# A change to a kernel

A Trainium2 kernel in raw Bass. Each change is traced through the code before it is run; then its result is given, and at the end why.

## The inputs

From the reference program:

~~~python
kernel_name = 'mk_xattn_ffn_d2_seqx_r8_1f18a5'
~~~

The reference program's inputs, by name, type and shape:

~~~text
x: float32 [8, 128, 128]
ctx_768: float32 [8, 128, 96]
L0_xattn_Wq: float32 [128, 128]
L0_xattn_bq: float32 [128]
L0_xattn_Wkv: float32 [256, 96]
L0_xattn_bkv: float32 [256]
L0_xattn_Wo: float32 [128, 128]
L0_xattn_bo: float32 [128]
L0_ffn_router_w: float32 [8, 128]
L0_ffn_expert_fc: float32 [8, 128, 512]
L0_ffn_expert_proj: float32 [8, 128, 512]
L1_xattn_Wq: float32 [128, 128]
L1_xattn_bq: float32 [128]
L1_xattn_Wk: float32 [96, 128]
L1_xattn_bk: float32 [128]
L1_xattn_Wv: float32 [96, 128]
L1_xattn_bv: float32 [128]
L1_xattn_Wo: float32 [128, 128]
L1_xattn_bo: float32 [128]
L1_ffn_Wg: float32 [128, 8]
L1_ffn_bg: float32 [8]
L1_ffn_W1: float32 [8, 128, 256]
L1_ffn_b1: float32 [8, 256]
L1_ffn_W2: float32 [8, 256, 128]
L1_ffn_b2: float32 [8, 128]
~~~

## The kernel

This version passes the check below. Parts that the changes do not touch are left out, as marked.

~~~python
import concourse.bass as bass
from concourse import mybir
from contextlib import ExitStack
import math
B, L, D = 8, 128, 128
M, DC = 128, 96
H, DH = 16, 8
E = 8
F0, F1 = 4 * D, 2 * D
N = B * L
P = 128
C0, C1 = F0 // P, F1 // P
HB = B // 2
# ... lines 14 to 16 left out
SCALE = float(DH) ** -0.5
# ... lines 18 to 23 left out
TRR = 4
FLOOR = 2.0 ** -96
# ... lines 26 to 32 stand in the diff
def columns(sizes):
    at, out = 0, {}
# ... lines 35 to 38 left out
A_AT, A_N = columns(A_COLS)
R_AT, R_N = columns(R_COLS)
def build(nc, x_in, ctx_in, wa_in, wr_in, fc_in, proj_in, w1_in, w2_in, b2_in, out):
# ... lines 42 to 47 left out
    with ctx:
        def sb(name, shape, dt=fp32):
            return ctx.enter_context(nc.sbuf_tensor(name, shape, dt))
        def sem(name):
            return ctx.enter_context(nc.semaphore(name))
        ident = sb("ident", [P, P])
        ones_bf = sb("ones_bf", [P, P], bf16)
        ones = sb("ones", [P, P])
        before = sb("before", [P, P], bf16)
        shift_row = sb("shift_row", [P, 1])
        first_use = sb("first_use", [P, 1])
        bk4 = sb("bk4", [P, 4])
        zero_rows = sb("zero_rows", [H, N // 2])
        minus_half = sb("minus_half", [P, B])
        rank_down = sb("rank_down", [P, E])
        earlier = sb("earlier", [P, E, E, HB])
# ... lines 64 to 67 left out
        ctxT = sb("ctxT", [DC, B * M])
        fc = sb("fc", [P, E, F0])
# ... lines 70 to 73 left out
        def wcol(layer, name):
            if layer == 0 and name in A_AT:
                lo, hi = A_AT[name]
                return wa[:, lo:hi]
            lo, hi = R_AT[name + str(layer) if name in ("wo", "bo") else name]
            return wr[:, lo:hi]
        xr = sb("xr", [P, B, D])
        xn = sb("xn", [P, B, D + 1])
        xT = sb("xT", [P, N])
        q4 = sb("q4", [P, 4, N])
        k4 = sb("k4", [P, 4, N])
# ... lines 85 to 98 left out
        qk_sums = sb("qk_sums", [P, 7])
# ... lines 100 to 112 left out
        base = sb("base", [P, 2, E])
# ... lines 114 to 125 left out
        dense = work[:, 0:2048].rearrange("p (i n) -> p i n", i=4)
# ... lines 127 to 134 left out
        ps = ctx.enter_context(nc.psum_tensor("ps", [P, 8, 512], fp32))
        s_wa, s_wq, s_wr = sem("s_wa"), sem("s_wq"), sem("s_wr")
        s_x = [sem(f"s_x{h}") for h in range(2)]
        s_ctx = [sem(f"s_ctx{h}") for h in range(2)]
        s_fc, s_b2, s_zero = sem("s_fc"), sem("s_b2"), sem("s_zero")
        s_w12 = [sem(f"s_w12_{e}") for e in range(E)]
        scattered = [sem(f"scattered{h}") for h in range(2)]
        pool_const = sem("pool_const")
        dve_const = sem("dve_const")
# ... lines 144 to 150 stand in the diff
        k_ps, k_sb, v_ps, v_sb, q_ps, q_sb = (sem(n) for n in ("k_ps", "k_sb", "v_ps", "v_sb", "q_ps", "q_sb"))
        guard_in, guard_cnt, guard_tot, guard_sb, nan_known, ot_guarded = (
            sem(n) for n in ("guard_in", "guard_cnt", "guard_tot", "guard_sb", "nan_known", "ot_guarded"))
        s_ps, s_top, top_clip, m_ps, m_sb = (sem(n) for n in ("s_ps", "s_top", "top_clip", "m_ps", "m_sb"))
        t_row = [sem(f"t_row{i}") for i in range(TRR)]
        st_ps, p_clamp = sem("st_ps"), sem("p_clamp")
        o_ps, o_sb, t_ps, att_sb, a_ps, ot_sb, y_ps = (
            sem(n) for n in ("o_ps", "o_sb", "t_ps", "att_sb", "a_ps", "ot_sb", "y_ps"))
        lg_ps, oh_rdy, cum_ps, slot_rdy, eid_rdy = (
            sem(n) for n in ("lg_ps", "oh_rdy", "cum_ps", "slot_rdy", "eid_rdy"))
        xsT_ps, xsT_sb, fc_rdy, h_ps, h_relu, h_sq, yt_ps, yt_sb = (
            sem(n) for n in ("xsT_ps", "xsT_sb", "fc_rdy", "h_ps", "h_relu", "h_sq", "yt_ps", "yt_sb"))
        lg1_ps, lg1_sub, lg1_exp, gates_rdy, b2_added = (
            sem(n) for n in ("lg1_ps", "lg1_sub", "lg1_exp", "gates_rdy", "b2_added"))
        up_ps, hT_rdy, dn_ps, x_exp = (sem(n) for n in ("up_ps", "hT_rdy", "dn_ps", "x_exp"))
        s_out = sem("s_out")
        xs_in = [[sem(f"xs_in{h}_{i}") for i in range(len(XS_PARTS))] for h in range(2)]
        b_done = sem("b_done")
        y_out = [[sem(f"y_out{h}_{i}") for i in range(YR)] for h in range(2)]
        tok_rdy, tok_base = sem("tok_rdy"), sem("tok_base")
        gathered = [sem(f"gathered{h}") for h in range(2)]
        CONSTS = 7
# ... lines 173 to 178 left out
        O_DONE.update({16: 5, 18: 6, 20: 7})
        O_T = {2 * b + 8: b for b in range(5)}
# ... lines 181 to 189 stand in the diff
        LN_BANK = [[4, 4], [1, 2], [0, None], [0, 6]]
        LG_BANK = (1, 7)
        B2_STEP = {0: ((0, 0),), 1: ((0, 1),), 2: ((0, 2),), 7: ((0, 3), (0, 4)), 8: ((0, 5), (0, 6)), 9: ((0, 7), (1, 0)),
                   10: ((1, 1), (1, 2)), 11: ((1, 3), (1, 4)), 12: ((1, 5), (1, 6)), 13: ((1, 7),)}
        B2_DONE = lambda idx: sum(len(B2_STEP.get(i, ())) for i in range(idx + 1))
# ... lines 195 to 198 left out
        RING = [{}, {}]
        for layer in range(2):
            for n in range(STEPS):
                m = n - LAG
                if layer == 1 and n == 7:
                    for i in range(4, 8):
                        RING[1]["q", i] = len(RING[1])
                if 0 <= m < 2 * B:
# ... lines 207 to 215 stand in the diff
        ring_no = lambda layer, what: len(RING[0]) * layer + RING[layer][what] + 1
        XT_NO = lambda k, half: 2 * k + half + 1 - (k == 3)
        block = ctx.enter_context(nc.Block())
        @block.sync
        def _(sp):
            sp.dma_start(ctxT[:, 0:512], ctx_in[:, 0:512]).then_inc(s_ctx[0], 16)
            sp.dma_start(wa[:, 0:A_FIRST], wa_in[:, 0:A_FIRST]).then_inc(s_wa, 16)
            sp.dma_start(xr[:, HB:B, :], x_in.rearrange("(b t) d -> t b d", t=L)[:, HB:B, :]).then_inc(s_x[1], 16)
# ... lines 224 to 259 stand in the diff
            sp.wait_ge(zero_rdy, 1)
            sp.dma_start(q4[DH:P:32, :, 0:N // 2], zero_rows[:]).then_inc(q_zeroed, 16)
            def slots_in(h):
                sp.wait_ge(scattered[h], 16 * HB)
                for i, (lo, hi) in enumerate(XS_PARTS):
                    sp.dma_start(xs[:, HT * h + lo:HT * h + hi, :],
                                 slots_x[h].rearrange("(t p) d -> p t d", p=P)[:, lo:hi, :]).then_inc(xs_in[h][i], 16)
            def outputs_in(h):
                for i in range(YR):
                    sp.wait_ge(y_out[h][i], 16 * ((HT + YR - 1 - i) // YR))
                sp.dma_start(yg[:, HB * h:HB * h + HB, :],
                             moe_y[h][0:HB * L, :].rearrange("(b p) d -> p b d", p=P)).then_inc(gathered[h], 16)
# ... lines 272 to 278 stand in the diff
            sp.wait_ge(yt_ps, TILES)
            shift_rows(1)
            expert_weights(E - 1)
            for half in range(2):
                sp.wait_ge(x_exp, E * (half + 1))
                sp.wait_ge(b2_added, E * (half + 1))
                sp.dma_start(out.rearrange("(b t) d -> t b d", t=L)[:, 4 * half:4 * half + 4, :],
                             xr[:, 4 * half:4 * half + 4, :]).then_inc(s_out, 16)
            sp.wait_ge(s_out, 32)
        @block.gpsimd
        def _(pool):
            count = [0]
            def link(ins):
                count[0] += 1
                ins.then_inc(pool_chain, 1)
                pool.wait_ge(pool_chain, count[0])
            nc.gpsimd.memset(ones[:], 1.0).then_inc(ones_rdy, 1)
            pool.wait_ge(ones_rdy, 1)
            nc.gpsimd.affine_select(out=ident[:], in_=ones[:], pattern=[[-1, P]], compare_op=ALU.is_equal,
                                    fill=0.0, base=0, channel_multiplier=1).then_inc(pool_const, 1)
            nc.gpsimd.memset(minus_half[:], -0.5).then_inc(pool_const, 1)
            nc.gpsimd.memset(xs[:, :, 0:D], 0.0).then_inc(pool_const, 1)
            nc.gpsimd.iota(rank_down[:], pattern=[[-1, E]], base=E, channel_multiplier=0,
                           allow_small_or_imprecise_dtypes=True).then_inc(pool_const, 1)
            nc.gpsimd.iota(tile_at[:], pattern=[[P, HT]], base=0, channel_multiplier=0,
                           allow_small_or_imprecise_dtypes=True).then_inc(pool_const, 1)
            nc.gpsimd.iota(full_at[:], pattern=[[P, HB]], base=0, channel_multiplier=0,
                           allow_small_or_imprecise_dtypes=True).then_inc(pool_const, 1)
            nc.gpsimd.iota(xs[:, :, D].rearrange("p (h t) -> p h t", h=2), pattern=[[0, 2], [P, HT]], base=HB * L,
# ... lines 308 to 320 stand in the diff
                nc.gpsimd.tensor_tensor(rstd[:, sl], ve[:, sl], minus_half[:, sl], ALU.pow).then_inc(ln_rstd, 1)
            def add_bo(layer, half):
                pool.wait_ge(s_wr, 16)
                pool.wait_ge(ln_norm, 4 * layer + half + 1)
                sl = slice(4 * half, 4 * half + 4)
# ... lines 326 to 333 stand in the diff
            def scatter(b):
                pool.indirect_dma_start(slots_x[b // HB], bass.IndirectOffsetOnAxis(slot_i[:, b:b + 1], 0),
                                        xn[:, b, :], None).then_inc(scattered[b // HB], 16)
# ... lines 337 to 358 left out
            for j in range(4 * B):
# ... lines 360 to 367 left out
                pool.wait_ge(b_done, ring_no(1, ("st", j)))
# ... lines 369 to 371 left out
        def _(act):
            act.dma_start(xr[:, 0:HB, :], x_in.rearrange("(b t) d -> t b d", t=L)[:, 0:HB, :]).then_inc(s_x[0], 16)
            act.dma_start(wa[:, A_FIRST:A_N], wa_in[:, A_FIRST:A_N]).then_inc(s_wq, 16)
            act.wait_ge(ones_rdy, 1)
            nc.scalar.activation(first_use[:], ones[:, 0:1], ACT.Identity)
            count = [0]
            def link(ins):
                count[0] += 1
                ins.then_inc(act_chain, 1)
                act.wait_ge(act_chain, count[0])
# ... lines 382 to 405 stand in the diff
                act.wait_ge(v_ps, 2 + half + 1)
                src = ps[:, V_BANK[1][half], :].rearrange("p (q g x) -> p q g x", g=4, x=16)
                dst = vaug[:].rearrange("p b (c j g) x -> p (b c) j g x", c=2, j=2)
                for j in range(2):
# ... lines 410 to 429 stand in the diff
            def attention(layer):
                def exp(j):
# ... lines 432 to 434 left out
                    nc.scalar.activation(PT[:, j % PTR, :], ps[:, ring_at(layer, ("st", j)), :], ACT.Exp,
                                         scale=SCALE).then_inc(b_done, 1)
# ... lines 437 to 445 left out
                    nc.scalar.activation(osb[:, b % 2, :], ps[:, 6, 0:256], ACT.Copy).then_inc(o_sb, 1)
                for n in range(STEPS):
# ... lines 448 to 468 stand in the diff
                        guard_evac()
                    if n in O_DONE:
# ... lines 471 to 483 left out
                sl = slice(4 * half, 4 * half + 4)
                nc.scalar.activation(pr[:, sl, :], lg[:, sl, :], ACT.Exp, scale=1.0 / TEMP).then_inc(lg1_exp, 1)
# ... lines 486 to 496 stand in the diff
                if t >= 2:
                    act.wait_ge(h_ps, t - 1)
                nc.scalar.activation(fcb[:, t % 2, :], fc[:, bass.ds(expert, 1), :].rearrange("p a f -> p (a f)"),
                                     ACT.Copy).then_inc(fc_rdy, 1)
            act.wait_ge(eid_rdy, 1)
            act.wait_ge(s_fc, 32)
# ... lines 503 to 521 left out
            for idx in range(2 * E):
                e = idx % E
                act.wait_ge(s_w12[e], 32)
                for c in range(C1):
# ... lines 526 to 528 left out
                    nc.scalar.activation(hT[:, idx % 2, c, :], ps[:, UP_BANK[idx % 2][c], :], ACT.Gelu,
                                         bias=w1[:, e, F1 + c:F1 + c + 1]).then_inc(hT_rdy, 1)
# ... lines 531 to 535 left out
        def _(dve):
            count = [0]
            def link(ins):
                count[0] += 1
                ins.then_inc(dve_chain, 1)
                dve.wait_ge(dve_chain, count[0])
# ... lines 542 to 551 left out
            def ln_normalise(k, half):
                dve.wait_ge(ln_rstd, 2 * k + half + 1)
                if k == 2:
                    dve.wait_ge(scattered[half], 16 * HB)
# ... lines 556 to 561 left out
            def v_evac(half):
                dve.wait_ge(v_ps, half + 1)
                src = ps[:, V_BANK[0][half], :].rearrange("p (q g x) -> p q g x", g=4, x=16)
                dst = vaug[:].rearrange("p b (c j g) x -> p (b c) j g x", c=2, j=2)
# ... lines 566 to 569 left out
            def attention(layer):
# ... lines 571 to 578 left out
                def norm(n, b):
# ... lines 580 to 586 left out
                    nc.vector.tensor_tensor(
# ... lines 588 to 590 left out
                        ALU.mult).then_inc(att_sb, 1)
# ... lines 592 to 595 left out
                    ins = nc.vector.tensor_scalar(OT[:, b, :], ps[:, 7, 256:384], wcol(layer, "bv"), None, ALU.add)
                    ins.then_inc(ot_sb, 1)
                def guarded(half):
                    dve.wait_ge(ot_sb, BB(1, 4 * half + 3))
                    sl = slice(4 * half, 4 * half + 4)
                    nc.vector.copy_predicated(OT[:, sl, :], nan_any[:, 0:1].unsqueeze(2).to_broadcast([P, 4, L]),
                                              vmean[:, sl].unsqueeze(2).to_broadcast([P, 4, L])).then_inc(ot_guarded, 1)
# ... lines 603 to 654 left out
            def guard_count():
                dve.wait_ge(b_done, ring_no(1, ("q", 7)))
                link(nc.vector.tensor_tensor(tn2[:], qk_sums[:], qk_sums[:], ALU.not_equal))
                nc.vector.tensor_reduce(nan_rows[:], tn2[:], axis=AX, op=ALU.add).then_inc(guard_cnt, 1)
            def guard_means():
                dve.wait_ge(guard_sb, 1)
                nc.vector.tensor_scalar(vmean[:], gsb[:, 0:B], 1.0 / M, wcol(1, "bv"), ALU.mult, ALU.add).then_inc(nan_known, 1)
                nc.vector.tensor_scalar(nan_any[:], gsb[:, B:B + 1], 0.5, None, ALU.is_gt).then_inc(nan_known, 1)
                dve.wait_ge(nan_known, 2)
            def tokens(h):
                for i in range(len(XS_PARTS)):
                    dve.wait_ge(xs_in[h][i], 16)
                nc.vector.tensor_copy(tok_i[:, HT * h:HT * h + HT], xs[:, HT * h:HT * h + HT, D]).then_inc(tok_rdy, 1)
# ... lines 668 to 697 left out
            def gate_values(half):
# ... lines 699 to 704 left out
                nc.vector.tensor_tensor(gates[:, sl, :], gates[:, sl, :], gsum[:, sl].unsqueeze(2).to_broadcast([P, 4, E]),
                                        ALU.mult).then_inc(gates_rdy, 1)
# ... lines 707 to 718 left out
            def place_slots(h):
                bs = slice(HB * h, HB * h + HB)
                link(nc.vector.tensor_tensor(oh2[:, bs, :], ps[:, ROUTE, 64:96].rearrange("p (b e) -> p b e", e=E),
                                             base[:, h, :].unsqueeze(1).to_broadcast([P, HB, E]), ALU.add))
                link(nc.vector.tensor_tensor(oh2[:, bs, :], oh2[:, bs, :], oh[:, bs, :], ALU.mult))
                link(nc.vector.tensor_reduce(slot_f[:, bs], oh2[:, bs, :], axis=AX, op=ALU.add))
                nc.vector.tensor_copy(slot_i[:, bs], slot_f[:, bs]).then_inc(slot_rdy, 1)
            def place_experts(h):
                link(nc.vector.tensor_tensor(cmp[:, h], base[:, h, :].unsqueeze(1).to_broadcast([P, HT, E]),
                                             tile_at[:].unsqueeze(2).to_broadcast([P, HT, E]), ALU.is_le))
                ts = slice(HT * h, HT * h + HT)
                link(nc.vector.tensor_reduce(eid_f[:, ts], cmp[:, h], axis=AX, op=ALU.add))
                nc.vector.tensor_scalar(eid[:, ts], eid_f[:, ts], 1.0, None, ALU.subtract).then_inc(eid_rdy, 1)
            def place(h):
                place_bases(h)
# ... lines 734 to 739 stand in the diff
            nc.vector.tensor_scalar(bk4[:], wcol(0, "bk"), shift_row[:, 0:1], None, ALU.subtract).then_inc(dve_const, 1)
# ... lines 741 to 759 left out
            def y_evac(t):
# ... lines 761 to 764 left out
                nc.vector.tensor_copy(ys[:, t % YR, :], ps[:, Y_BANK, 0:D]).then_inc(yt_sb, 1)
            xsT_evac(0)
            for t in range(TILES):
# ... lines 768 to 772 left out
                nc.vector.tensor_tensor(h2[:, t % 2, :], hr[:, t % 2, :], hr[:, t % 2, :], ALU.mult).then_inc(h_sq, 1)
# ... lines 774 to 793 left out
            for idx in range(2 * E):
# ... lines 795 to 801 left out
                for i in range(4):
                    b = 4 * half + i
                    ins = nc.vector.scalar_tensor_tensor(xr[:, b, :], ps[:, DN_BANK[idx % 2], 128 * i:128 * i + 128],
# ... lines 805 to 819 left out
                for h, x in B2_STEP.get(idx, ()):
                    for b in range(4 * h, 4 * h + 4):
                        ins = nc.vector.scalar_tensor_tensor(xr[:, b, :], b2[:, x, :], gates[:, b, x:x + 1], xr[:, b, :],
                                                             ALU.mult, ALU.add)
                    ins.then_inc(b2_added, 1)
                    if (h, x) == B2_STEP[idx][0] and len(B2_STEP[idx]) > 1 and B2_STEP[idx][1][0] == h:
                        dve.wait_ge(b2_added, B2_DONE(idx) - 1)
# ... lines 827 to 835 stand in the diff
                    b = 4 * half + i
                    ins = mm(ps[:, V_BANK[layer][half], 128 * i:128 * i + 128], ctxT[:, M * b:M * b + M],
                             wcol(layer, "wv")[0:DC, :], start=True, stop=True)
                ins.then_inc(v_ps, 1)
            def ln_transpose(k, half):
                pe.wait_ge(ln_norm, 2 * k + half + 1)
# ... lines 842 to 905 stand in the diff
                        pe.wait_ge(s_top, SB(layer, 2 * n - 2))
# ... lines 907 to 913 stand in the diff
                        pe.wait_ge(t_row[b % TRR], 16 * ((BB(layer, b) - 1) // TRR + 1))
                    if ring_no(layer, ("st", 2 * m + 1)) > 3:
                        pe.wait_ge(b_done, ring_no(layer, ("st", 2 * m + 1)) - 3)
                def score(n, i, k):
                    b, u = divmod(n, 2)
                    r = 32 * (2 * u + i)
                    ins = mm(ps[:, S_BANK(layer, 2 * n + i), P * k:P * k + P], q4[r:r + 32, k, L * b:L * b + L],
                             k4[r:r + 32, k, M * b:M * b + M], start=True, stop=True, tile_position=(r, 0))
                    if k == 3:
                        ins.then_inc(s_ps, 1)
                def score_t(m, i, k):
                    b, u = divmod(m, 2)
# ... lines 926 to 930 left out
                def top_transpose(b):
# ... lines 932 to 935 left out
                    if b == 0 and layer == 0:
                        pe.wait_ge(q_sb, 3)
# ... lines 938 to 944 left out
                def values(j):
# ... lines 946 to 948 left out
                    if layer == 0:
                        pe.wait_ge(b_done, ring_no(0, ("st", j)))
# ... lines 951 to 980 left out
                def out_proj(half):
# ... lines 982 to 988 stand in the diff
                        pe.wait_ge(ot_guarded, half + 1)
                    for i in range(4):
                        ins = mm(ps[:, y_bank(layer, half), 128 * i:128 * i + 128], OT[:, 4 * half + i, :], wcol(layer, "wo"),
                                 start=True, stop=True)
                    ins.then_inc(y_ps, 1)
                for n in range(STEPS):
# ... lines 995 to 1019 left out
                    for u in VALUE_UNITS.get(n, ()):
                        values(2 * u)
                        values(2 * u + 1)
                    if layer == 1 and n == 11:
                        pe.wait_ge(guard_in, 1)
                        pe.wait_ge(guard_cnt, 1)
                        mm(ps[:, 6, 256:256 + B], wcol(1, "wv")[0:DC, :], ctxsum[:], start=True, stop=True)
                        mm(ps[:, 6, 256 + B:256 + B + 1], ones[:], nan_rows[:], start=True, stop=True).then_inc(guard_tot, 1)
                    if n in O_T and not grouped(n):
# ... lines 1029 to 1039 stand in the diff
                        ln_transpose(3, 0)
                    if layer == 1 and n == 20:
# ... lines 1042 to 1048 left out
            def gate_scores(half):
                pe.wait_ge(ln_xT, XT_NO(3, half))
# ... lines 1051 to 1054 left out
            def expert_up(idx):
                half, e = divmod(idx, E)
                if idx == 0:
                    pe.wait_ge(b_done, ring_no(1, ("st", 4 * B - 1)))
# ... lines 1059 to 1065 left out
            def expert_down(idx):
# ... lines 1067 to 1072 left out
                for i in range(4):
                    for c in range(C1):
                        ins = mm(ps[:, DN_BANK[idx % 2], P * i:P * i + P], hT[:, idx % 2, c, P * i:P * i + P], w2[:, e, c, :],
                                 start=(c == 0), stop=(c == C1 - 1))
                ins.then_inc(dn_ps, 1)
# ... lines 1078 to 1084 stand in the diff
                    b = HB * h + i
                    ins = mm(ps[:, ROUTE, E * i:E * i + E], xT[:, L * b:L * b + L], wcol(0, "rw"), start=True, stop=True)
                ins.then_inc(lg_ps, 1)
            def ranks(h):
                pe.wait_ge(oh_rdy, h + 1)
                mine = oh[:, HB * h:HB * h + HB, :]
                mm(ps[:, ROUTE, 64:96], before[:], mine.rearrange("p b e -> p (b e)"), start=True, stop=False)
                for b in range(HB - 1):
                    mm(ps[:, ROUTE, 64 + E * (b + 1):96].rearrange("p (b e) -> p b e", e=E), ones_bf[:],
                       mine[:, b:b + 1, :].to_broadcast([P, HB - 1 - b, E]), start=False, stop=(b == HB - 2))
                for b in range(HB):
                    ins = mm(ps[:, ROUTE, 96:104], ones_bf[:], mine[:, b, :], start=(b == 0), stop=(b == HB - 1))
                ins.then_inc(cum_ps, 1)
            pe.wait_ge(ones_rdy, 1)
            for i in range(12):
                mm(ps[:, 7, 0:P], ones[:], ones[:], start=True, stop=True)
# ... lines 1101 to 1114 stand in the diff
            v_proj(1, 1)
            ln_transpose(1, 1)
            def xs_transpose(t):
# ... lines 1118 to 1122 left out
                nc.tensor.transpose(ps[:, XT_BANK, 0:P], xs[:, t, 0:D], ident[:]).then_inc(xsT_ps, 1)
# ... lines 1124 to 1144 left out
            for t in range(TILES):
# ... lines 1146 to 1154 left out
                if t == 1:
                    ranks(1)
# ... lines 1157 to 1163 stand in the diff
            for idx in range(2 * E):
                expert_down(idx)
# ... lines 1166 to 1172 left out
def kernel(**inputs):
# ... lines 1174 to 1176 left out
    def get(name):
        return np.asarray(inputs[name])
    def rows(a):
        out = np.zeros((P, a.shape[1]), a.dtype)
        out[:a.shape[0]] = a
        return out
    def spaced(a):
        out = np.zeros((a.shape[0], 4, 4, 32), a.dtype)
        out[..., 0:DH] = a.reshape(a.shape[0], 4, 4, DH)
        return out.reshape(a.shape[0], 512)
    def groups(a):
        return a.reshape(a.shape[0], 4, 4, DH).transpose(0, 2, 3, 1).reshape(a.shape[0], D)
    def bias4(a):
        out = np.zeros((4, 32, 4), a.dtype)
        out[:, 0:DH, :] = a.reshape(4, 4, DH).transpose(1, 2, 0)
        return out.reshape(P, 4)
    def spread(a):
        return np.broadcast_to(a[None, :], (P, a.shape[0]))
    vperm = np.array([DH * (4 * k + 2 * c + j) + d for c in range(2) for k in range(4) for j in range(2) for d in range(DH)])
    kv = get("L0_xattn_Wkv").reshape(H, 2, DH, DC)
    bkv = get("L0_xattn_bkv").reshape(H, 2, DH)
# ... lines 1198 to 1203 stand in the diff
        wk=groups(rows(get("L1_xattn_Wk"))), wv=rows(get("L1_xattn_Wv")[:, vperm]), wq=groups(get("L1_xattn_Wq")),
        bq=groups(get("L1_xattn_bq")[None]).T,
        wq4=spaced(get("L1_xattn_Wq")), bq4=bias4(get("L1_xattn_bq")),
        bk=groups(get("L1_xattn_bk")[None]).T, bv=get("L1_xattn_bv")[vperm][:, None],
        wo1=get("L1_xattn_Wo")[vperm], bo1=spread(get("L1_xattn_bo")), wg=get("L1_ffn_Wg"), bg=spread(get("L1_ffn_bg")))
    arrays = dict(
        x=get("x").reshape(N, D),
        ctxT=get("ctx_768").reshape(B * M, DC).T,
        wa=np.concatenate([layer0[n] for n in A_COLS], axis=1),
        wr=np.concatenate([rest[n] for n in R_COLS], axis=1),
        fc=get("L0_ffn_expert_fc").transpose(1, 0, 2),
# ... lines 1215 to 1227 left out
~~~

## The check

Each version is built for the chip and then run in the instruction-level simulator with its race detector on. The run must end, and the outputs must be finite and agree with the reference within bounds. A version can fail by a data race, a semaphore race, a deadlock, NaN or inf, wrong values, a read of memory that it has not written, or a refusal by the build. The simulator fills memory that was never written with NaN and refuses most reads of bytes that still belong to an earlier tile.

## Change 1, to the kernel above

~~~diff
--- before.py
+++ after.py
@@ -26,7 +26,7 @@
 FLOOR_SHIFT = -CLAMP + 96 * math.log(2.0) / SCALE
 GATE_EPS = 1e-9
 LN_EPS = 1e-5
-A_COLS = dict(wk=512, wv=128, bk=4, bv=1, bq=4, wq=512)
+A_COLS = dict(wk=512, wv=128, bk=4, bv=1, bq=4, wq=512, wkd=128, bkd=1, wqd=128, bqd=1)
 R_COLS = dict(wo0=128, bo0=128, rw=8, wk=128, wv=128, wq=128, bq=1, wq4=512, bq4=4, bk=1, bv=1, wo1=128, bo1=128,
               wg=8, bg=8)
 A_FIRST = 512 + 128 + 4 + 1
@@ -144,7 +144,8 @@
         ones_rdy, v_clear = sem("ones_rdy"), sem("v_clear")
         zero_rdy, q_zeroed = sem("zero_rdy"), sem("q_zeroed")
         k_in = [sem(f"k_in{h}") for h in range(2)]
-        q_in = [sem(f"q_in{h}") for h in range(2)]
+        q_in = sem("q_in")
+        kb_in, qb_in, k_fill, q_fill = sem("kb_in"), sem("qb_in"), sem("k_fill"), sem("q_fill")
         dve_chain, act_chain, pool_chain = sem("dve_chain"), sem("act_chain"), sem("pool_chain")
         ln_var, ln_rstd, ln_norm, ln_tr, ln_xT = (sem(n) for n in ("ln_var", "ln_rstd", "ln_norm", "ln_tr", "ln_xT"))
         bo_added = sem("bo_added")
@@ -181,9 +182,8 @@
         O_T.update({17: 5, 19: 6, 21: 7})
         A_T = {10: 0, 12: 1, 14: 2, 15: 3, 17: 4, 18: 5, 20: 6, 22: 7}
         grouped = lambda n: n % 2 == 0 and n <= 2 * B
-        Q_STEP = {4: (4,), 5: (5,), 6: (6, 7)}
         FLIP = 2 * (1 - LAG % 2)
-        K_BANK = [[0, 1, 2, 3, 4, 5, 6, 3], [0, 1]]
+        K_BANK = [[0, 1, 2, 3, 4], [0, 1]]
         S_BANK = lambda layer, j: j if layer == 1 and j < 6 else j % 3
         Q_BANK = [[5, 6, 7, 3], [2]]
         V_BANK = [[5, 6], [7, 6]]
@@ -207,9 +207,8 @@
                     RING[layer]["st", 2 * m] = len(RING[layer])
                 if 0 <= m < 2 * B:
                     RING[layer]["st", 2 * m + 1] = len(RING[layer])
-                if layer == 0:
-                    for i in Q_STEP.get(n, ()):
-                        RING[0]["q", i] = len(RING[0])
+                if layer == 0 and n == 4:
+                    RING[0]["q"] = len(RING[0])
                 if layer == 1 and n == 6:
                     RING[1]["ln"] = len(RING[1])
         ring_at = lambda layer, what: 3 + RING[layer][what] % 3
@@ -224,36 +223,42 @@
             sp.dma_start(ctxT[:, 512:1024], ctx_in[:, 512:1024]).then_inc(s_ctx[1], 16)
             sp.dma_start(wr[:], wr_in).then_inc(s_wr, 16)
             sp.dma_start(proj[:], proj_in).then_inc(s_fc, 16)
-            sp.wait_ge(pool_const, CONSTS)
-            sp.wait_ge(tok_base, 1)
-            for h in range(2):
+            def zero_slots(h):
+                sp.wait_ge(pool_const, CONSTS)
+                sp.wait_ge(tok_base, 1)
                 sp.dma_start(slots_x[h].rearrange("(t p) d -> p t d", p=P),
                              xs[:, HT * h:HT * h + HT, :]).then_inc(s_zero, 16)
-            sp.dma_start(fc[:], fc_in).then_inc(s_fc, 16)
             def shift_rows(layer):
                 for b in range(B):
                     sp.wait_ge(m_sb, BB(layer, b))
                     sp.dma_start(q4[DH:P:32, :, L * b:L * b + L], mT[:, b % TRR, :]).then_inc(t_row[b % TRR], 16)
                     if layer == 1 and b >= 1:
                         expert_weights(b - 1)
+                    if layer == 0 and b == 1:
+                        sp.wait_ge(q_fill, 1)
+                        sp.wait_ge(b_done, ring_no(0, "q"))
+                        spread(q4, 3, 1, qb_in)
+                        sp.dma_start(fc[:], fc_in).then_inc(s_fc, 16)
+                    if layer == 0 and b in (3, 4):
+                        zero_slots(b - 3)
             def expert_weights(e):
                 sp.dma_start(w1[:, e, :], w1_in[:, e, :]).then_inc(s_w12[e], 16)
                 sp.dma_start(w2[:, e], w2_in[:, e]).then_inc(s_w12[e], 16)
             def keys_in(h):
-                sp.wait_ge(k_sb, 8 + h + 1)
+                sp.wait_ge(k_sb, 5 + h + 1)
                 if h == 1:
                     sp.wait_ge(st_ps, 4 * B)
                 spread(k4, h, h, k_in[h])
-            def queries_in(h):
-                if h == 0:
-                    sp.wait_ge(q_sb, 5)
-                else:
-                    sp.wait_ge(b_done, ring_no(1, ("q", 1)))
-                spread(q4, 2 + h, h, q_in[h], 4 - 2 * h)
-            def spread(dst, i, h, landed, groups=4):
-                for g in range(groups):
+            def queries_in():
+                sp.wait_ge(q_sb, 5)
+                spread(q4, 2, 0, q_in)
+            def spread(dst, i, h, landed):
+                for g in range(4):
                     sp.dma_start(dst[32 * g:32 * g + DH, :, 512 * h:512 * h + 512],
                                  dense[32 * g:32 * g + 32, i, :]).then_inc(landed, 16)
+            sp.wait_ge(k_fill, 1)
+            sp.wait_ge(k_sb, 5)
+            spread(k4, 1, 1, kb_in)
             shift_rows(0)
             keys_in(0)
             keys_in(1)
@@ -272,7 +277,7 @@
             slots_in(0)
             slots_in(1)
             outputs_in(0)
-            queries_in(0)
+            queries_in()
             outputs_in(1)
             sp.dma_start(b2[:], b2_in).then_inc(s_b2, 16)
             sp.wait_ge(fc_rdy, TILES)
@@ -308,13 +313,6 @@
                            channel_multiplier=1, allow_small_or_imprecise_dtypes=True).then_inc(tok_base, 1)
             nc.gpsimd.iota(xn[:, :, D].rearrange("p (h b) -> p h b", h=2), pattern=[[0, 2], [L, HB]], base=0,
                            channel_multiplier=1, allow_small_or_imprecise_dtypes=True)
-            link(nc.gpsimd.memset(earlier[:], float(P)))
-            nc.gpsimd.affine_select(out=earlier[:], in_=earlier[:], pattern=[[1, E], [-1, E], [0, HB]],
-                                    compare_op=ALU.is_gt, fill=0.0, base=0, channel_multiplier=0).then_inc(pool_const, 1)
-            link(nc.gpsimd.memset(ones_bf[:], 1.0))
-            link(nc.gpsimd.affine_select(out=before[:], in_=ones_bf[:], pattern=[[1, P]], compare_op=ALU.is_gt,
-                                         fill=0.0, base=0, channel_multiplier=-1))
-            nc.gpsimd.memset(zero_rows[:], 0.0).then_inc(zero_rdy, 1)
             def rsqrt(k, half):
                 pool.wait_ge(ln_var, 2 * k + half + 1)
                 sl = slice(4 * half, 4 * half + 4)
@@ -326,8 +324,17 @@
                 nc.gpsimd.tensor_tensor(xr[:, sl, :], xr[:, sl, :],
                                         wcol(layer, "bo").unsqueeze(1).to_broadcast([P, 4, D]),
                                         ALU.add).then_inc(bo_added, 1)
+            pool.wait_ge(pool_const, 2)
             rsqrt(0, 0)
+            link(nc.gpsimd.memset(earlier[:], float(P)))
+            nc.gpsimd.affine_select(out=earlier[:], in_=earlier[:], pattern=[[1, E], [-1, E], [0, HB]],
+                                    compare_op=ALU.is_gt, fill=0.0, base=0, channel_multiplier=0).then_inc(pool_const, 1)
+            link(nc.gpsimd.memset(ones_bf[:], 1.0))
+            link(nc.gpsimd.affine_select(out=before[:], in_=ones_bf[:], pattern=[[1, P]], compare_op=ALU.is_gt,
+                                         fill=0.0, base=0, channel_multiplier=-1))
             rsqrt(0, 1)
+            nc.gpsimd.memset(q4[:, :, 512:1024], 0.0).then_inc(q_fill, 1)
+            nc.gpsimd.memset(zero_rows[:], 0.0).then_inc(zero_rdy, 1)
             add_bo(0, 0)
             add_bo(0, 1)
             rsqrt(1, 0)
@@ -382,24 +389,31 @@
             def ln_evac(k, half):
                 act.wait_ge(ln_tr, 2 * k + half + 1)
                 if k == 1 and half == 0:
-                    act.wait_ge(q_ps, 8)
+                    act.wait_ge(q_ps, 5)
                 if k == 2:
                     act.wait_ge(lg_ps, half + 1)
                 if k == 3 and half == 0:
-                    act.wait_ge(q_ps, 13)
+                    act.wait_ge(q_ps, 10)
                 nc.scalar.activation(xT[:, 512 * half:512 * half + 512], ps[:, LN_BANK[k][half], :],
                                      ACT.Copy).then_inc(ln_xT, 1)
             def ln_evac_ring():
                 act.wait_ge(ln_tr, 6)
                 act.wait_ge(lg_ps, 2)
                 nc.scalar.activation(xT[:, 512:1024], ps[:, ring_at(1, "ln"), :], ACT.Copy).then_inc(b_done, 1)
-            def keys_evac(layer, i):
-                act.wait_ge(k_ps, 8 * layer + i + 1)
-                half, k = divmod(i, 4)
-                nc.scalar.activation(k4[:, k, 512 * half:512 * half + 512], ps[:, K_BANK[layer][i], :], ACT.Identity,
-                                     bias=bk4[:, k:k + 1]).then_inc(k_sb, 1)
+            def keys_evac(i):
+                act.wait_ge(k_ps, i + 1)
+                nc.scalar.activation(k4[:, i, 0:512], ps[:, K_BANK[0][i], :], ACT.Identity,
+                                     bias=bk4[:, i:i + 1]).then_inc(k_sb, 1)
+            def second_keys_evac():
+                act.wait_ge(k_ps, 5)
+                nc.scalar.activation(dense[:, 1, :], ps[:, K_BANK[0][4], :], ACT.Identity,
+                                     bias=wcol(0, "bkd")).then_inc(k_sb, 1)
+            def second_queries_evac():
+                act.wait_ge(q_ps, 5)
+                nc.scalar.activation(dense[:, 3, :], ps[:, ring_at(0, "q"), :], ACT.Identity,
+                                     bias=wcol(0, "bqd")).then_inc(b_done, 1)
             def dense_keys_evac(half):
-                act.wait_ge(k_ps, 8 + half + 1)
+                act.wait_ge(k_ps, 5 + half + 1)
                 nc.scalar.activation(dense[:, half, :], ps[:, K_BANK[1][half], :], ACT.Identity, bias=wcol(1, "bk"),
                                      accum_out=qk_sums[:, half:half + 1]).then_inc(k_sb, 1)
             def values_evac(half):
@@ -410,20 +424,19 @@
                     ins = nc.scalar.activation(dst[:, 8 * half:8 * half + 8, j, :, 8 * j:8 * j + 8],
                                                src[:, :, :, 8 * j:8 * j + 8], ACT.Copy)
                 ins.then_inc(v_sb, 1)
-            def queries_evac(layer, i):
-                act.wait_ge(q_ps, 8 * layer + i + 1)
-                half, k = divmod(i, 4)
-                nc.scalar.activation(q4[:, k, 512 * half:512 * half + 512], ps[:, Q_BANK[layer][i], :], ACT.Identity,
-                                     bias=wcol(layer, "bq")[:, k:k + 1]).then_inc(q_sb, 1)
+            def queries_evac(i):
+                act.wait_ge(q_ps, i + 1)
+                nc.scalar.activation(q4[:, i, 0:512], ps[:, Q_BANK[0][i], :], ACT.Identity,
+                                     bias=wcol(0, "bq")[:, i:i + 1]).then_inc(q_sb, 1)
             def dense_queries_evac():
-                act.wait_ge(q_ps, 9)
+                act.wait_ge(q_ps, 6)
                 nc.scalar.activation(dense[:, 2, :], ps[:, Q_BANK[1][0], :], ACT.Identity, bias=wcol(1, "bq"),
                                      accum_out=qk_sums[:, 2:3]).then_inc(q_sb, 1)
-            def queries_evac_ring(layer, i):
-                act.wait_ge(q_ps, 5 * layer + i + 1)
-                nc.scalar.activation(q4[:, i % 4, 512:1024], ps[:, ring_at(layer, ("q", i)), :], ACT.Identity,
-                                     bias=wcol(layer, "bq4" if layer else "bq")[:, i % 4:i % 4 + 1],
-                                     accum_out=qk_sums[:, i - 1:i] if layer else None).then_inc(b_done, 1)
+            def queries_evac_ring(i):
+                act.wait_ge(q_ps, i + 3)
+                nc.scalar.activation(q4[:, i - 4, 512:1024], ps[:, ring_at(1, ("q", i)), :], ACT.Identity,
+                                     bias=wcol(1, "bq4")[:, i - 4:i - 3],
+                                     accum_out=qk_sums[:, i - 1:i]).then_inc(b_done, 1)
             def guard_evac():
                 act.wait_ge(guard_tot, 1)
                 nc.scalar.activation(gsb[:], ps[:, 6, 256:256 + B + 1], ACT.Copy).then_inc(guard_sb, 1)
@@ -448,21 +461,19 @@
                     m = n - LAG
                     if layer == 1 and n == 7:
                         for i in range(4, 8):
-                            queries_evac_ring(1, i)
+                            queries_evac_ring(i)
                     if 0 <= m < 2 * B:
                         exp(2 * m)
                     if n % 2 == 0 and 2 <= n <= 2 * B:
                         top_evac(n // 2 - 1)
                     if 0 <= m < 2 * B:
                         exp(2 * m + 1)
-                    if layer == 0 and n < 2:
-                        keys_evac(0, 4 + 2 * n)
-                        keys_evac(0, 5 + 2 * n)
+                    if layer == 0 and n == 0:
+                        second_keys_evac()
                     if layer == 0 and n == 2:
                         ln_evac(0, 1)
-                    if layer == 0:
-                        for i in Q_STEP.get(n, ()):
-                            queries_evac_ring(0, i)
+                    if layer == 0 and n == 4:
+                        second_queries_evac()
                     if layer == 1 and n == 6:
                         ln_evac_ring()
                     if layer == 1 and n == 11:
@@ -486,11 +497,11 @@
             act.wait_ge(s_wa, 16)
             act.wait_ge(dve_const, 1)
             for i in range(3):
-                keys_evac(0, i)
+                keys_evac(i)
             ln_evac(0, 0)
-            keys_evac(0, 3)
+            keys_evac(3)
             for i in range(4):
-                queries_evac(0, i)
+                queries_evac(i)
             attention(0)
             def fc_copy(t):
                 expert = act.value_load(eid[0:1, t:t + 1], min_val=0, max_val=E - 1)
@@ -734,6 +745,9 @@
                 place_slots(h)
             dve.wait_ge(pool_const, 1)
             link(nc.vector.tensor_reduce(shift_row[:], ident[:, DH:P:32], axis=AX, op=ALU.add))
+            nc.vector.tensor_scalar(k4[:, :, 512:1024].rearrange("p a (r n) -> p a r n", n=P),
+                                    ones[:].unsqueeze(1).unsqueeze(1).to_broadcast([P, 4, 4, P]), shift_row[:, 0:1], -1.0,
+                                    ALU.mult, ALU.mult).then_inc(k_fill, 1)
             dve.wait_ge(s_x[0], 16)
             ln_stats(0, 0)
             dve.wait_ge(s_wa, 16)
@@ -827,9 +841,11 @@
         @block.tensor
         def _(pe):
             mm = nc.tensor.matmul
-            def k_proj(layer, i):
-                half, k = divmod(i, 4) if layer == 0 else (i, 0)
-                mm(ps[:, K_BANK[layer][i], :], wcol(layer, "wk")[0:DC, P * k:P * k + P],
+            def k_proj(i):
+                mm(ps[:, K_BANK[0][i], :], wcol(0, "wk")[0:DC, P * i:P * i + P], ctxT[:, 0:512],
+                   start=True, stop=True).then_inc(k_ps, 1)
+            def dense_keys(layer, half):
+                mm(ps[:, K_BANK[0][4] if layer == 0 else K_BANK[1][half], :], wcol(layer, "wk" if layer else "wkd")[0:DC, :],
                    ctxT[:, 512 * half:512 * half + 512], start=True, stop=True).then_inc(k_ps, 1)
             def v_proj(layer, half):
                 for i in range(4):
@@ -842,64 +858,58 @@
                 for i in range(4):
                     ins = nc.tensor.transpose(ps[:, LN_BANK[k][half], 128 * i:128 * i + 128], xn[:, 4 * half + i, 0:D], ident[:])
                 ins.then_inc(ln_tr, 1)
-            def q_proj(layer, i):
-                half, k = divmod(i, 4) if layer == 0 else (i, 0)
-                if k == 0:
-                    pe.wait_ge(ln_xT, 4 * layer + half + 1)
-                mm(ps[:, Q_BANK[layer][i], :], wcol(layer, "wq")[:, P * k:P * k + P], xT[:, 512 * half:512 * half + 512],
+            def q_proj(i):
+                if i == 0:
+                    pe.wait_ge(ln_xT, 1)
+                mm(ps[:, Q_BANK[0][i], :], wcol(0, "wq")[:, P * i:P * i + P], xT[:, 0:512],
                    start=True, stop=True).then_inc(q_ps, 1)
+            def dense_queries():
+                pe.wait_ge(ln_xT, 5)
+                mm(ps[:, Q_BANK[1][0], :], wcol(1, "wq"), xT[:, 0:512], start=True, stop=True).then_inc(q_ps, 1)
             def second_half(layer, n):
                 if layer == 0 and n == 0:
                     pe.wait_ge(ln_xT, 1)
                     pe.wait_ge(s_ctx[1], 16)
-                    k_proj(0, 4)
-                    pe.wait_ge(q_sb, 1)
-                    k_proj(0, 5)
-                if layer == 0 and n == 1:
-                    pe.wait_ge(q_sb, 2)
-                    k_proj(0, 6)
-                    pe.wait_ge(q_sb, 4)
-                    k_proj(0, 7)
+                    dense_keys(0, 1)
                 if layer == 0 and n == 2:
                     pe.wait_ge(k_sb, 5)
                     ln_transpose(0, 1)
-                    pe.wait_ge(k_sb, 6)
+                    pe.wait_ge(q_sb, 1)
                     v_proj(0, 0)
                 if layer == 0 and n == 3:
-                    pe.wait_ge(k_sb, 7)
+                    pe.wait_ge(q_sb, 2)
                     v_proj(0, 1)
-                if layer == 0:
-                    for i in Q_STEP.get(n, ()):
-                        query(0, i)
+                if layer == 0 and n == 4:
+                    pe.wait_ge(b_done, ring_no(0, "q") - 3)
+                    mm(ps[:, ring_at(0, "q"), :], wcol(0, "wqd"), xT[:, 512:1024], start=True, stop=True).then_inc(q_ps, 1)
                 if layer == 1 and n == 6:
                     pe.wait_ge(b_done, ring_no(1, "ln") - 3)
                     pe.wait_ge(ln_norm, 6)
                     for i in range(4):
                         ins = nc.tensor.transpose(ps[:, ring_at(1, "ln"), 128 * i:128 * i + 128], xn[:, 4 + i, 0:D], ident[:])
                     ins.then_inc(ln_tr, 1)
-            def query(layer, i):
-                pe.wait_ge(b_done, ring_no(layer, ("q", i)) - 3)
-                mm(ps[:, ring_at(layer, ("q", i)), :], wcol(layer, "wq4" if layer else "wq")[:, P * (i - 4):P * (i - 4) + P], xT[:, 512:1024],
-                   start=True, stop=True).then_inc(q_ps, 1)
             def second_queries():
                 pe.wait_ge(b_done, ring_no(1, "ln"))
                 for i in range(4, 8):
-                    query(1, i)
+                    pe.wait_ge(b_done, ring_no(1, ("q", i)) - 3)
+                    mm(ps[:, ring_at(1, ("q", i)), :], wcol(1, "wq4")[:, P * (i - 4):P * (i - 4) + P], xT[:, 512:1024],
+                       start=True, stop=True).then_inc(q_ps, 1)
             def attention(layer):
                 def scores(n):
                     b, u = divmod(n, 2)
-                    if u == 0 and b % 4 == 0:
-                        if layer == 1:
-                            pe.wait_ge(k_in[b // 4], 64)
-                            pe.wait_ge(q_zeroed, 16)
-                        else:
-                            pe.wait_ge(k_sb, b + 4)
-                        if b == 4:
-                            pe.wait_ge(b_done, ring_no(layer, ("q", 7)))
-                        elif layer == 1:
-                            pe.wait_ge(q_in[0], 64)
-                        else:
-                            pe.wait_ge(q_sb, 4)
+                    if layer == 0 and n == 0:
+                        pe.wait_ge(k_sb, 4)
+                        pe.wait_ge(q_sb, 4)
+                    if layer == 0 and n == 8:
+                        pe.wait_ge(kb_in, 64)
+                        pe.wait_ge(qb_in, 64)
+                    if layer == 1 and n == 0:
+                        pe.wait_ge(k_in[0], 64)
+                        pe.wait_ge(q_zeroed, 16)
+                        pe.wait_ge(q_in, 64)
+                    if layer == 1 and n == 8:
+                        pe.wait_ge(k_in[1], 64)
+                        pe.wait_ge(b_done, ring_no(1, ("q", 7)))
                     if layer == 1 and n == 3:
                         pe.wait_ge(s_top, SB(layer, 1))
                     elif n >= (4 if layer else 1):
@@ -907,7 +917,7 @@
                 def scores_t(m):
                     b, u = divmod(m, 2)
                     if m == 0 and layer == 0:
-                        pe.wait_ge(k_sb, 8)
+                        pe.wait_ge(k_sb, 5)
                         pe.wait_ge(ln_xT, 2)
                         pe.wait_ge(v_sb, 1)
                     if u == 0:
@@ -982,7 +992,7 @@
                     pe.wait_ge(s_wr, 16)
                     pe.wait_ge(s_top, SB(layer, 4 * B - 3 + half))
                     if layer == 0 and half == 1:
-                        pe.wait_ge(k_sb, 10)
+                        pe.wait_ge(k_sb, 7)
                     if layer == 0:
                         pe.wait_ge(ot_sb, BB(0, 4 * half + 3))
                     else:
@@ -1029,11 +1039,11 @@
                         o_transpose(n, O_T[n])
                     if layer == 0 and n == 16:
                         pe.wait_ge(s_top, SB(0, 4 * B - 1))
-                        k_proj(1, 0)
+                        dense_keys(1, 0)
                     if layer == 0 and n == 17:
                         ln_transpose(1, 0)
                     if layer == 0 and n == 18:
-                        k_proj(1, 1)
+                        dense_keys(1, 1)
                         ranks(0)
                     if layer == 1 and n == 18:
                         pe.wait_ge(s_top, SB(1, 4 * B - 2))
@@ -1078,7 +1088,7 @@
             def router(h):
                 pe.wait_ge(ln_xT, 3 + h)
                 if h == 0:
-                    pe.wait_ge(k_sb, 9)
+                    pe.wait_ge(k_sb, 6)
                 if h == 1:
                     pe.wait_ge(eid_rdy, 1)
                 for i in range(HB):
@@ -1101,14 +1111,14 @@
             pe.wait_ge(s_ctx[0], 16)
             pe.wait_ge(s_wa, 16)
             for i in range(4):
-                k_proj(0, i)
+                k_proj(i)
             pe.wait_ge(pool_const, 1)
             ln_transpose(0, 0)
             pe.wait_ge(s_wq, 16)
             for i in range(3):
-                q_proj(0, i)
+                q_proj(i)
             pe.wait_ge(k_sb, 4)
-            q_proj(0, 3)
+            q_proj(3)
             attention(0)
             pe.wait_ge(slot_rdy, 1)
             v_proj(1, 0)
@@ -1157,7 +1167,7 @@
                 if t == 17:
                     ln_transpose(2, 0)
                 if t == 18:
-                    q_proj(1, 0)
+                    dense_queries()
             down(TILES - 1)
             pe.wait_ge(yt_sb, TILES)
             attention(1)
@@ -1198,6 +1208,8 @@
     layer0 = dict(
         wk=spaced(rows(kv[:, 0].reshape(D, DC).T)), wv=rows(kv[:, 1].reshape(D, DC)[vperm].T),
         wq=spaced(get("L0_xattn_Wq").T), bq=bias4(get("L0_xattn_bq")),
+        wkd=groups(rows(kv[:, 0].reshape(D, DC).T)), bkd=groups(bkv[:, 0].reshape(1, D)).T,
+        wqd=groups(get("L0_xattn_Wq").T), bqd=groups(get("L0_xattn_bq")[None]).T,
         bk=bias4(bkv[:, 0].reshape(D)), bv=bkv[:, 1].reshape(D)[vperm][:, None])
     rest = dict(
         wo0=get("L0_xattn_Wo").T[vperm], bo0=spread(get("L0_xattn_bo")), rw=get("L0_ffn_router_w").T,
~~~

### Trace

**Step 1, hunks in order.**
- A_COLS gains wkd, bkd, wqd, bqd (258 columns of `wa`); A_FIRST stays 645.
- `q_in` becomes one semaphore; kb_in, qb_in, k_fill and q_fill are new.
- Q_STEP goes; K_BANK[0] is cut to [0,1,2,3,4].
- RING[0] loses four "q" entries and gains one at n == 4.
- SP: zero_slots and the fc load move into shift_rows(0); spreads are added to the second halves of k4 and q4; keys_in counts change.
- Pool: earlier, ones_bf, before and zero_rows move behind rsqrt; `pool_const` 2 is waited for; q4's second half is memset.
- ACT: the second half is evacuated into dense[:,1] and dense[:,3]; counts change.
- DVE: k4's second half is filled.
- PE: dense_keys, dense_queries, new waits.
- Host: the four new arrays.

**Step 2, layout of the dense halves.** Does the spread put head rows where `spaced` put them? `spaced` gives column k*128 + 32g + d. `groups` transposes (k,g,d) to (g,d,k), so a dense row is 32g + 4d + k. The DMA reads `dense[32 * g:32 * g + 32, i, :]` in order (d,k,n) into `dst[32 * g:32 * g + DH, :, ...]`, which is (d,k,n): 32*512 = 8*4*512 elements. They match. The biases are [128,1] each, and wkd has 128 rows through `rows`, so the concatenation along axis 1 holds.

**Step 3, the rows the spread does not write.** Old k4 took bias bk4 = bk - shift_row, that is -1 at rows 8, 40, 72, 104 and 0 at the other padding. The fill computes ones * shift_row * -1: the same -1, and -0.0 elsewhere. Its output and its broadcast input are both [128,4,4,128]. It reads `ones` after `dve.wait_ge(pool_const, 1)`, and Pool waited on `ones_rdy` before that increment; shift_row is complete through `link`. For q4 the memset gives 0 on padding and on the shift row. Layer 1 spreads only rows 0 to 7 of k4, so the -1 row stays for it, as needed.

**Step 4, k4 second half ordering.** SP runs `sp.wait_ge(k_fill, 1)`, `sp.wait_ge(k_sb, 5)`, then four DMAs at 16 each. PE waits `kb_in` 64 at n == 8, the first score with b = 4. No DMA is relied on by queue order: the full count of 64 on a semaphore of its own is waited for, as the Trainium skill's DMA page asks. score_t for b = 4 has m = 8 and follows scores(8).

**Step 5, q4 second half ordering.** At b == 1 SP waits q_fill 1 and b_done for "q", then spreads; PE waits `qb_in` 64 at n == 8. The shift-row DMAs for b = 4 to 7 follow q_fill in SP order and touch rows 8, 40, 72, 104, disjoint from the spread. DMAs for b = 0 and 1 touch columns below 256. Pool's memset covers only 512:1024, ACT's evacuation in layer 0 only 0:512. Closed.

**Step 6, can SP and PE block each other?** SP first needs k_sb 5: PE issues dense_keys(0,1) at n == 0 after ln_xT 1, and ACT evacuates it at n == 0. For b = 1 SP needs m_sb of batch 1 and the "q" evacuation of step 4. All of these come from steps before n = 8. After the spread SP goes on to b = 2 with no wait on PE step 8. zero_slots at b = 3 waits pool_const 7; the seventh increment (`earlier`) follows rsqrt(0,0), which needs ln_var 1. DVE reaches ln_stats(0,0) after pool_const 1 and s_x[0], on the printed lines. No cycle.

**Step 7, counts.** k_ps and k_sb: 4 + 1 in layer 0, then 6 and 7. dense_keys_evac waits 5+half+1, keys_in 6 and 7, router 6, out_proj 7. q_ps: 4 + 1 = 5, dense_queries 6, ring queries 7 to 10. `act.wait_ge(q_ps, i + 3)` gives 7 for i = 4 and 10 for i = 7; ln_evac waits 5 and 10. q_sb: 4, then 5; queries_in waits 5. ln_xT is still 5 at the dense layer-1 query. All agree.

**Step 8, ring.** Layer 0 had 32 + 4 = 36 entries; now 32 + 1 = 33, still a multiple of 3. So layer 1 entry 0 is number 34, in bank 3, and needs number 31, whose index 30 is also bank 3. ACT evacuates "q" after exp(2m+1) of step 4, the order in which RING adds it. PE's place for second_half in the step is not printed. Its mm reads xT[:,512:1024]; the printed `pe.wait_ge(ln_xT, 2)` is in scores_t(0). The removed query(0,4) sat in the same second_half call with the same ring index, and it too carried no ln_xT wait. The printed change removes no wait there.

**Step 9, PSUM banks at the start.** Keys use 0 to 3, ln_transpose 4, queries 5, 6, 7, and 3 after k_sb 4. dense_keys writes bank 4 after ln_xT 1, when ln_evac(0,0) has read it. ln_transpose(0,1) takes bank 4 after k_sb 5. v_proj takes bank 5 after q_sb 1 and bank 6 after q_sb 2. Ring bank 3 was last read by query evacuation 3, and scores(0) waits q_sb 4. Bank 4 is freed by ln_xT 2, bank 5 by v_sb 1, both in scores_t(0). Score banks 0 to 2 are behind k_sb 4. Nothing is left unordered here.

**Step 10, new weight columns.** wkd, bkd, wqd and bqd lie past column 645, so they arrive with s_wq. PE waits s_wq before q_proj, hence before dense_keys. ACT reads bkd after k_ps 5 and bqd after q_ps 5, both behind that PE wait.

**Step 11, dense reuse.** dense[:,1] is rewritten by dense_keys_evac(1) after k_ps 7. PE issues that at n == 18, after waiting kb_in 64 at n == 8, so the first spread has read it. dense[:,3] is read by the qb spread, also complete by n == 8. Whether other names alias `work` during early layer 0 stands in lines 114 to 134, left out; no printed line shows a conflict.

**Step 12, Pool moves.** rsqrt(0,0) reads minus_half, formerly behind the links; `pool.wait_ge(pool_const, 2)` now covers it, since minus_half is the second increment. `before` and `ones_bf` are linked ahead of rsqrt(0,1), so ln_rstd 2, then ln_norm 2 on PE, orders them before ranks(0). zero_rows has its own zero_rdy. The affine_select on `before` follows the linked ones_bf memset.

**Step 13, zero_slots later.** xs and its index column are covered by pool_const 7 and tok_base. s_zero still totals 32; the scatter's wait on it is left out. xs is reloaded only after `scattered`. Should xs share memory with attention buffers, this longer life would matter; no printed line says so.

**Step 14, weighing.** No printed line yields a fault. The riskiest new access is the spread into q4's second half over the Pool memset; `sp.wait_ge(q_fill, 1)` before it and `pe.wait_ge(qb_in, 64)` after it close it. What doubt remains sits in the unprinted aliases of `work` and xs. The forecast is a pass.

Verdict before the run: it passes the check (chance of passing: 82 in 100).

### Result

The version passed the check.

## Why change 1 passed

A near version failed with a data race:

~~~text
RaceCondition: Single-core race (core 0)
READ(minus_half) without proper synchronization with prior op WRITE(minus_half) which is Pool instruction #8, but this READ is only synchronized with Pool instructions through #7.
Prior Instruction I-180 :  PL Memset out=[dt.float32@minus_half_set:[[8, 128], [1, 8]]] mode=Const constant=3204448256  update:S[pool_const]++1
Current Instruction I-188 :  PL TensorTensor wait:S[ln_var]>=1 out=[dt.float32@rstd_set:[[8, 128], [1, 4]]] in=[dt.float32@ve_set:[[8, 128], [1, 4]], dt.float32@minus_half_set:[[8, 128], [1, 4]]] op=AluOpType.pow  update:S[ln_rstd]++1
~~~

From that version to this one:

~~~diff
--- before.py
+++ after.py
@@ -325,4 +325,5 @@
                                         wcol(layer, "bo").unsqueeze(1).to_broadcast([P, 4, D]),
                                         ALU.add).then_inc(bo_added, 1)
+            pool.wait_ge(pool_const, 2)
             rsqrt(0, 0)
             link(nc.gpsimd.memset(earlier[:], float(P)))
~~~

The most fragile place is the moved `rsqrt(0, 0)` on Pool. It reads `minus_half`, written by `nc.gpsimd.memset(minus_half[:], -0.5).then_inc(pool_const, 1)`. In the kernel before the change, `rsqrt(0, 0)` came after the linked memsets of `earlier` and `ones_bf` and the linked `before` select; each `link` makes Pool wait on `pool_chain` for a later instruction, and that ordered the memset before the read. The change puts `rsqrt(0, 0)` ahead of those links, so that protection is gone.

The added `pool.wait_ge(pool_const, 2)` replaces it. Only Pool instructions are printed incrementing `pool_const`: the `ident` select is the first, the `minus_half` memset the second.

The near version lacks exactly this line. Its message names the pair: the Pool memset I-180 as instruction #8 and the `pow` I-188, whose read is synchronized with Pool only through #7. The `ln_var` wait in I-188 does not cover #8. The rule, from the message, is that Pool order alone does not count as synchronization in the detector.

The other new accesses have their own waits: `sp.wait_ge(q_fill, 1)` and `pe.wait_ge(qb_in, 64)` around the `q4` spread, `k_fill` and `kb_in` around `k4`.

The trace in hindsight. The forecast was right. Step 12 decided it: it saw that `minus_half` was "formerly behind the links" and closed it with `pool.wait_ge(pool_const, 2)`, since `minus_half` is the second increment. Step 14 named the `q4` spread as riskiest, while the near version's run shows what the wait in step 12 prevents. Recounted: 258 added columns, 33 ring entries in layer 0, and `pool_const` reaching 7 with `earlier`. Steps 11 and 13 left open aliases of `work` and `xs` behind left-out lines, and step 8 the unprinted place of `second_half` within the step; the pass settles these for the simulator's run, not for the chip.

To carry over. When a Pool instruction is moved ahead of linked instructions, check which of its operands were ordered only by those links, and that a wait on the increment of the writer or of a later Pool compute instruction, counted in Pool's program order and made by Pool itself or reaching it through other engines' waits and increments, or an explicit drain, now stands before the read.
